# A change to a kernel

A Trainium2 kernel in raw Bass. Each change is traced through the code before it is run; then its result is given, and at the end why.

## The inputs

From the reference program:

~~~python
kernel_name = 'mk_macaron_d1_jaxref_r8_6e96cd'
~~~

The reference program's inputs, by name, type and shape:

~~~text
L0_attn_x: float32 [4, 1024, 256]
L0_attn_WQ: float32 [2048, 256]
L0_attn_bQ: float32 [2048]
L0_attn_WK: float32 [512, 256]
L0_attn_bK: float32 [512]
L0_attn_WV: float32 [512, 256]
L0_attn_bV: float32 [512]
L0_attn_proj: float32 [2048, 256]
L0_ffn_w_gate_router: float32 [8, 256]
L0_ffn_w_gate_proj: float32 [8, 96, 256]
L0_ffn_w_up_proj: float32 [8, 96, 256]
L0_ffn_w_down_proj: float32 [8, 256, 96]
~~~

## The kernel

This version passes the check below. Parts that the changes do not touch are left out, as marked.

~~~python
from contextlib import ExitStack
import numpy as np
import concourse.bass as bass
from concourse import mybir
F32 = mybir.dt.float32
F32R = mybir.dt.float32r
BF16 = mybir.dt.bfloat16
U32 = mybir.dt.uint32
ALU = mybir.AluOpType
ACT = mybir.ActivationFunctionType
AX = mybir.AxisListType
P = 128
B, T, D = 4, 1024, 256
KD = D // P
TILES = B * T // P
E, FE = 8, 96
F = E * FE
FB = F // P
CT = 4
CN = CT * P
CHUNKS = TILES // CT
HS, NH, NG = 128, 16, 4
R = NH // NG
QT = T // P
EPS = 1e-5
MASKED = -3.0e38
def need(eng, sem, value):
    if isinstance(value, int) and value <= 0:
        return
    eng.wait_ge(sem, value)
class Chain:
    def __init__(self, nc, eng, sem, base, spare):
        self.nc, self.eng, self.sem, self.base, self.spare, self.n = nc, eng, sem, base, spare, 0
    def link(self, ins):
        self.n += 1
        ins.then_inc(self.sem, 1)
    def settle(self):
        self.eng.wait_ge(self.sem, self.base + self.n)
    def settle_first(self):
        self.settle()
        self.nc.vector.memset(self.spare, 0.0)
def load_table(nc, act, warm, function):
    act.wait_ge(warm["set"], 1)
    nc.scalar.activation(warm["out"], warm["in"], function)
def split_terms(hi_a, lo_a, hi_b, lo_b):
    return [(hi_a, hi_b), (hi_a, lo_b), (lo_a, hi_b)]
def as_f32(ap):
    return ap.bitcast(F32)
def prep_buffers(sb):
    return {
        "stats": sb("stats", [P, CT, 6]), "mv": sb("mv", [P, CT, 2]), "veps": sb("veps", [P, CT]),
        "rstd": sb("rstd", [P, CT]), "xn": sb("xn", [P, CT, D]),
        "xt_hi": sb("xt_hi", [P, 2, KD, CN], F32R), "xt_lo": sb("xt_lo", [P, 2, KD, CN], F32R),
        "lg_t": sb("lg_t", [2 * E, CN]), "lg": sb("lg", [P, CT, E]),
        "top": sb("top", [P, CT, 8]), "top_i": sb("top_i", [P, CT, 8], U32), "top_f": sb("top_f", [P, CT, 2]),
        "gap": sb("gap", [P, CT]), "th": sb("th", [P, CT]), "spare": sb("spare", [P, 1]),
        "prob": sb("prob", [P, CT, 2]), "one1": sb("one1", [P, CT, E]), "one2": sb("one2", [P, CT, E]),
        "wtok": sb("wtok", [P, CT, E]), "wsp": sb("wsp", [P, CT, 2, E], F32R),
        "wt": sb("wt", [2 * E, 2, CN], F32R),
    }
class Prep:
    VSTEPS = 7
    def __init__(self, nc, x, consts, w, buf, sem, x_in=None):
        self.nc, self.x, self.consts, self.w, self.x_in = nc, x, consts, w, x_in
        self.buf = buf
        self.stats_done, self.rstd_done, self.xn_done = sem("stats_done"), sem("rstd_done"), sem("xn_done")
        self.xt_made, self.xt_hi_done, self.xt_lo_done = sem("xt_made"), sem("xt_hi_done"), sem("xt_lo_done")
        self.lg_made, self.lg_t_done, self.lg_tok_made = sem("lg_made"), sem("lg_t_done"), sem("lg_tok_made")
        self.gap_done, self.th_done, self.prob_done = sem("gap_done"), sem("th_done"), sem("prob_done")
        self.one_done, self.wstep, self.wsp_done = sem("one_done"), sem("wstep"), sem("wsp_done")
        self.wt_made, self.wt_done = sem("wt_made"), sem("wt_done")
        self.consts_set = sem("consts_set")
        self.statstep, self.vstep, self.pstep = sem("statstep"), sem("vstep"), sem("pstep")
    def rstd_of(self, pool, c):
        nc, buf = self.nc, self.buf
        pool.wait_ge(self.stats_done, c + 1)
        nc.gpsimd.tensor_tensor(buf["veps"][:, :], buf["mv"][:, :, 1], self.consts["eps"][:, :],
                                ALU.add).then_inc(self.pstep, 1)
        pool.wait_ge(self.pstep, c + 1)
        nc.gpsimd.tensor_tensor(buf["rstd"][:, :], buf["veps"][:, :], self.consts["mhalf"][:, :],
                                ALU.pow).then_inc(self.rstd_done, 1)
    def token_weights(self, pool, c):
        tt, buf = self.nc.gpsimd.tensor_tensor, self.buf
# ... lines 84 to 92 left out
        pool.wait_ge(self.wstep, steps * (c + 1))
        tt(wsp[:, :, 1, :], wtok[:, :, :], as_f32(wsp[:, :, 0, :]), ALU.subtract).then_inc(self.wsp_done, 1)
    def xt_high(self, act, c, par, k, bank):
        act.wait_ge(self.xt_made, KD * c + k + 1)
        self.nc.scalar.activation(self.buf["xt_hi"][:, par, k, :], bank, ACT.Copy).then_inc(self.xt_hi_done, 1)
    def logits_out(self, act, c, bank):
        act.wait_ge(self.lg_made, c + 1)
        self.nc.scalar.activation(self.buf["lg_t"][:, :], bank[0:2 * E, :], ACT.Copy).then_inc(self.lg_t_done, 1)
    def pair_weights(self, act, c):
        buf, copy = self.buf, self.nc.scalar.activation
        act.wait_ge(self.gap_done, c + 1)
        copy(buf["th"][:, :], buf["gap"][:, :], ACT.Tanh, scale=0.5).then_inc(self.th_done, 1)
        act.wait_ge(self.th_done, c + 1)
        copy(buf["prob"][:, :, 0], buf["th"][:, :], ACT.Copy, bias=0.25, scale=0.25)
        copy(buf["prob"][:, :, 1], buf["th"][:, :], ACT.Copy, bias=0.25, scale=-0.25).then_inc(self.prob_done, 1)
    def weights_out(self, act, c, par, bank):
        act.wait_ge(self.wt_made, c + 1)
        self.nc.scalar.activation(self.buf["wt"][:, par, :], bank[0:2 * E, :], ACT.Copy).then_inc(self.wt_done, 1)
    def statistics(self, dve, c):
        nc, buf = self.nc, self.buf
        if self.x_in is not None:
            dve.wait_ge(self.x_in, 16 * (c + 1))
        chain = Chain(nc, dve, self.statstep, CT * c, buf["spare"][:, :])
        for k in range(CT):
            chain.link(nc.vector.bn_stats(buf["stats"][:, k, :], self.x[:, c * CT + k, :]))
        chain.settle_first()
        for k in range(CT):
            last = nc.vector.bn_aggr(buf["mv"][:, k, :], buf["stats"][:, k, :])
        last.then_inc(self.stats_done, 1)
    def normalise(self, dve, c):
        buf = self.buf
        dve.wait_ge(self.rstd_done, c + 1)
        need(dve, self.xt_made, KD * c)
        for k in range(CT):
            last = self.nc.vector.tensor_scalar(buf["xn"][:, k, :], self.x[:, c * CT + k, :], buf["mv"][:, k, 0:1],
                                                buf["rstd"][:, k:k + 1], ALU.subtract, ALU.mult)
        last.then_inc(self.xn_done, 1)
    def xt_low(self, dve, c, par, k, bank):
        dve.wait_ge(self.xt_hi_done, KD * c + k + 1)
        self.nc.vector.tensor_tensor(self.buf["xt_lo"][:, par, k, :], bank, as_f32(self.buf["xt_hi"][:, par, k, :]),
                                     ALU.subtract).then_inc(self.xt_lo_done, 1)
    def top_two(self, dve, c, bank):
        nc, buf = self.nc, self.buf
        lg, top, top_i = buf["lg"], buf["top"], buf["top_i"]
        chain = Chain(nc, dve, self.vstep, self.VSTEPS * c, buf["spare"][:, :])
        dve.wait_ge(self.lg_tok_made, c + 1)
        chain.link(nc.vector.tensor_copy(lg[:, :, :], bank[:, 0:CT * E].rearrange("p (k e) -> p k e", e=E)))
        chain.settle_first()
        for k in range(CT):
            chain.link(nc.vector.max(top[:, k, :], lg[:, k, :]))
        chain.settle()
        nc.vector.tensor_tensor(buf["gap"][:, :], top[:, :, 0], top[:, :, 1], ALU.subtract).then_inc(self.gap_done, 1)
        for k in range(CT):
            last = nc.vector.max_index(top_i[:, k, :], top[:, k, :], lg[:, k, :])
        chain.link(last)
        chain.settle()
        chain.link(nc.vector.tensor_copy(buf["top_f"][:, :, :], top_i[:, :, 0:2]))
        chain.settle()
        i8 = self.consts["iota"][:, :].rearrange("p (k e) -> p k e", e=E)
        for r in range(2):
            last = nc.vector.tensor_tensor(buf[f"one{r + 1}"][:, :, :], i8,
                                           buf["top_f"][:, :, r:r + 1].broadcast_to([P, CT, E]), ALU.is_equal)
        last.then_inc(self.one_done, 1)
        assert chain.n == self.VSTEPS
    def transposes(self, pe, c, k, bank):
        pe.wait_ge(self.xn_done, c + 1)
        if k > 0:
            pe.wait_ge(self.xt_lo_done, KD * c + k)
        self.transpose(c, k, bank)
    def transpose(self, c, k, bank):
        for t in range(CT):
            last = self.nc.tensor.transpose(bank[:, t * P:(t + 1) * P], self.buf["xn"][:, t, k * P:(k + 1) * P],
                                            self.consts["ident"][:, :])
        last.then_inc(self.xt_made, 1)
    def logits(self, pe, c, par, bank):
        pe.wait_ge(self.xt_lo_done, KD * (c + 1))
        terms = [(k, self.buf[xt]) for xt in ("xt_hi", "xt_lo") for k in range(KD)]
        for i, (k, xt) in enumerate(terms):
            last = self.nc.tensor.matmul(bank[0:2 * E, :], self.w["rt"][:, k, :], xt[:, par, k, :],
                                         start=i == 0, stop=i == len(terms) - 1)
        last.then_inc(self.lg_made, 1)
    def logits_by_token(self, pe, c, bank):
        pe.wait_ge(self.lg_t_done, c + 1)
        for t in range(CT):
            last = self.nc.tensor.matmul(bank[:, t * E:(t + 1) * E], self.buf["lg_t"][:, t * P:(t + 1) * P],
                                         self.consts["pair"][:, :], start=True, stop=True)
        last.then_inc(self.lg_tok_made, 1)
    def weights_by_feature(self, pe, c, bank):
        pe.wait_ge(self.wsp_done, c + 1)
        for t in range(CT):
            last = self.nc.tensor.transpose(bank[0:2 * E, t * P:(t + 1) * P],
                                            as_f32(self.buf["wsp"][:, t, :, :]).rearrange("p a e -> p (a e)"),
                                            self.consts["ident"][:, :])
        last.then_inc(self.wt_made, 1)
def moe_phase(nc, name, x, consts, w, banks, prep, warm, load=None, store=None, fold=None, after=None):
    put_off = fold is None
    ident, sel, pair, iota = consts["ident"], consts["sel"], consts["pair"], consts["iota"]
    with ExitStack() as ctx:
        def sb(n, shape, dt=F32):
            return ctx.enter_context(nc.sbuf_tensor(f"{name}_{n}", shape, dt))
        def sem(n):
            return ctx.enter_context(nc.semaphore(f"{name}_{n}"))
        xt_hi, xt_lo, wt = prep.buf["xt_hi"], prep.buf["xt_lo"], prep.buf["wt"]
# ... lines 196 to 202 left out
        wb_ps, dn_ps, misc_ps = banks["q"][0][:, :], [banks["q"][1], banks["q"][2]], banks["q"][3][:, :]
# ... lines 204 to 208 left out
        if load is not None:
# ... lines 210 to 212 left out
            raw_sel = sb("raw_sel", [2 * E, FB, P], BF16)
# ... lines 214 to 226 left out
            GATE_READY, UP_READY, DN_READY = 1 + KD, 1 + 2 * KD, 2 + 2 * KD
        if load is not None or store is not None:
            @block.sync
            def _(sp):
                if load is not None:
                    for c in range(CHUNKS):
                        sp.dma_start(x[:, c * CT:(c + 1) * CT, :], load["x"][:, c * CT:(c + 1) * CT, :]).then_inc(x_in, 16)
                        if c == 0:
                            sp.dma_start(ident[:, :], load["ident"]).then_inc(id_in, 16)
                        sp.wait_ge(x_in, 16 * (c + 1))
                    for n in ("ident_b", "mask_b"):
# ... lines 238 to 246 left out
                if store is not None:
                    stores = [(c * CT, CT) for c in range(CHUNKS - 1)] + [(t, 1) for t in range(TILES - CT, TILES)]
                    for t, n in stores:
                        sp.wait_ge(dn_free, t + n + 2)
                        sp.dma_start(store["out"][:, t:t + n, :], x[:, t:t + n, :]).then_inc(store["sem"], 16)
                    sp.wait_ge(store["sem"], 16 * len(stores))
        @block.gpsimd
        def _(pool):
# ... lines 255 to 280 left out
        def _(act):
            if load is not None:
# ... lines 283 to 285 left out
                for k in range(KD):
                    act.dma_start(raw_gu[:, k, F:2 * F], load["w_up"][:, k, :]).then_inc(up_in[k], 16)
                act.dma_start(pair[:, :], load["pair"]).then_inc(small_in, 16)
                act.dma_start(iota[:, :], load["iota"]).then_inc(small_in, 16)
                act.dma_start(raw_sel[:, :, :], load["sel"]).then_inc(small_in, 16)
                act.dma_start(raw_dn[:, :, :], load["w_down"]).then_inc(dn_in, 16)
                load_table(nc, act, warm, ACT.Silu)
                def weight_high(n):
                    arrived, raw, high, _ = parts[n]
                    act.wait_ge(arrived, 16)
                    nc.scalar.activation(high, raw, ACT.Copy).then_inc(whigh, 1)
            def silu(c, fb):
                n = c * FB + fb
                act.wait_ge(gate_made, n + 1)
                need(act, gu_done, n - 1)
                nc.scalar.activation(sg[:, fb % 2, :], gate_ps[fb % 2], ACT.Silu).then_inc(silu_done, 1)
            def hi(c, par, fb):
                act.wait_ge(hid_done, c * FB + fb + 1)
                nc.scalar.activation(h_hi[:, par, fb, :], hid[:, fb % 2, :], ACT.Copy).then_inc(hi_done, 1)
            def chunk(c, par, last, first=False):
                if load is None or not first:
                    silu(c, 0)
                    if first:
                        prep.xt_high(act, c + 1, 1 - par, 0, misc_ps)
                    silu(c, 1)
                    hi(c, par, 0)
                    if first:
                        prep.xt_high(act, c + 1, 1 - par, 1, misc_ps)
                    hi(c, par, 1)
                if not last and not first:
                    prep.xt_high(act, c + 1, 1 - par, 0, misc_ps)
                    prep.xt_high(act, c + 1, 1 - par, 1, misc_ps)
                silu(c, 2)
                if not last:
                    prep.logits_out(act, c + 1, misc_ps)
                hi(c, par, 2)
                silu(c, 3)
                hi(c, par, 3)
                silu(c, 4)
                if not last:
                    prep.pair_weights(act, c + 1)
                hi(c, par, 4)
                silu(c, 5)
                if not last:
                    prep.weights_out(act, c + 1, 1 - par, misc_ps)
                hi(c, par, 5)
            if load is not None:
                for n in range(GATE_READY):
                    weight_high(n)
                prep.xt_high(act, 0, 0, 0, misc_ps)
                prep.xt_high(act, 0, 0, 1, banks["q"][0][:, :])
                for n in range(GATE_READY, UP_READY):
                    weight_high(n)
                prep.logits_out(act, 0, misc_ps)
                silu(0, 0)
                act.wait_ge(small_in, 16 * 3)
                nc.scalar.activation(sel[:, :, :], raw_sel[:, :, :], ACT.Copy).then_inc(sel_done, 1)
                prep.pair_weights(act, 0)
                silu(0, 1)
                prep.weights_out(act, 0, 0, misc_ps)
                prep.xt_high(act, 1, 1, 0, misc_ps)
                hi(0, 0, 0)
                prep.xt_high(act, 1, 1, 1, misc_ps)
                hi(0, 0, 1)
                weight_high(UP_READY)
            chunk(0, 0, False, first=True)
            with act.Fori(0, (CHUNKS - 2) // 2) as j:
                chunk(2 * j + 1, 1, False)
                chunk(2 * j + 2, 0, False)
            chunk(CHUNKS - 1, 1, True)
            if fold is not None:
                fold.act(act)
                load_table(nc, act, warm, ACT.Exp)
        @block.vector
        def _(dve):
            if load is not None:
                def weight_low(n):
                    _, raw, high, low_part = parts[n]
                    dve.wait_ge(whigh, n + 1)
                    nc.vector.tensor_tensor(low_part, raw, as_f32(high), ALU.subtract).then_inc(wlow, 1)
            def gate_up(c, fb):
                n = c * FB + fb
                dve.wait_ge(silu_done, n + 1)
                dve.wait_ge(up_made, n + 1)
                nc.vector.tensor_tensor(gu[:, fb % 2, :], sg[:, fb % 2, :], up_ps[fb % 2], ALU.mult).then_inc(gu_done, 1)
            def weigh(c, fb):
                n = c * FB + fb
                dve.wait_ge(wb_made, n + 1)
                dve.wait_ge(gu_done, n + 1)
                nc.vector.tensor_tensor(hid[:, fb % 2, :], gu[:, fb % 2, :], wb_ps, ALU.mult).then_inc(hid_done, 1)
            def low(c, par, fb):
                n = c * FB + fb
                dve.wait_ge(hi_done, n + 1)
                nc.vector.tensor_tensor(h_lo[:, par, fb, :], hid[:, fb % 2, :], as_f32(h_hi[:, par, fb, :]),
                                        ALU.subtract).then_inc(lo_done, 1)
            def residual(c, k):
                dve.wait_ge(dn_made, CT * c + k + 1)
                nc.vector.tensor_tensor(x[:, c * CT + k, :], dn_ps[k % 2][:, 0:D], x[:, c * CT + k, :],
                                        ALU.add).then_inc(dn_free, 1)
            def chunk(c, par, first, last):
                opened = first and load is not None
                if not last and not first:
                    prep.statistics(dve, c + 1)
                if not opened:
                    gate_up(c, 0)
                if not first:
                    low(c - 1, 1 - par, FB - 1)
                weigh(c, 0)
                if first:
                    prep.xt_low(dve, c + 1, 1 - par, 0, misc_ps)
                elif not last:
                    prep.normalise(dve, c + 1)
                gate_up(c, 1)
                low(c, par, 0)
                weigh(c, 1)
                if first:
                    prep.xt_low(dve, c + 1, 1 - par, 1, misc_ps)
                low(c, par, 1)
                if opened:
                    weight_low(UP_READY)
                for k in range(CT):
                    if not first and not (put_off and last and k >= CT - KD):
                        residual(c - 1, k)
                    if not last and not first and k % (CT // KD) == 0:
                        prep.xt_low(dve, c + 1, 1 - par, k // (CT // KD), misc_ps)
                gate_up(c, 2)
                weigh(c, 2)
                gate_up(c, 3)
                low(c, par, 2)
                weigh(c, 3)
                if not last:
                    prep.top_two(dve, c + 1, misc_ps)
                gate_up(c, 4)
                low(c, par, 3)
                weigh(c, 4)
                gate_up(c, 5)
                low(c, par, 4)
                weigh(c, 5)
            nc.vector.memset(prep.buf["spare"][:, :], 0.0).then_inc(dn_free, 2)
            if load is not None:
                prep.statistics(dve, 0)
                prep.normalise(dve, 0)
                for n in range(GATE_READY):
                    weight_low(n)
                prep.xt_low(dve, 0, 0, 0, misc_ps)
                prep.xt_low(dve, 0, 0, 1, banks["q"][0][:, :])
                for n in range(GATE_READY, UP_READY):
                    weight_low(n)
                prep.statistics(dve, 1)
                dve.wait_ge(small_in, 16 * 3)
                prep.top_two(dve, 0, misc_ps)
                gate_up(0, 0)
                prep.normalise(dve, 1)
            chunk(0, 0, True, False)
            with dve.Fori(0, (CHUNKS - 2) // 2) as j:
                chunk(2 * j + 1, 1, False, False)
                chunk(2 * j + 2, 0, False, False)
            chunk(CHUNKS - 1, 1, False, True)
            low(CHUNKS - 1, 1, FB - 1)
            if fold is not None:
                after.statistics(dve, 0)
                after.normalise(dve, 0)
                fold.dve(dve)
            else:
                for k in range(CT - KD, CT):
                    residual(CHUNKS - 2, k)
            for k in range(CT):
                residual(CHUNKS - 1, k)
        @block.tensor
        def _(pe):
            def product(out, block_of, par):
                terms = [(k, a, b) for a, b in split_terms("gu_hi", "gu_lo", xt_hi, xt_lo) for k in range(KD)]
                for i, (k, a, b) in enumerate(terms):
                    last = nc.tensor.matmul(out, w[a][:, k, block_of], b[:, par, k, :],
                                            start=i == 0, stop=i == len(terms) - 1)
                return last
            def gate(c, par, fb):
                need(pe, silu_done, c * FB + fb - 1)
                product(gate_ps[fb % 2], slice(fb * P, (fb + 1) * P), par).then_inc(gate_made, 1)
            def up(c, par, fb):
                need(pe, gu_done, c * FB + fb - 1)
                product(up_ps[fb % 2], slice(F + fb * P, F + (fb + 1) * P), par).then_inc(up_made, 1)
            def weight(c, par, fb):
                need(pe, hid_done, c * FB + fb)
                if fb == 0:
                    pe.wait_ge(prep.wt_done, c + 1)
                nc.tensor.matmul(wb_ps, sel[:, fb, :], wt[:, par, :], start=True, stop=True).then_inc(wb_made, 1)
            def down(c, par, t):
                if t == 0:
                    pe.wait_ge(lo_done, FB * (c + 1))
                    if load is not None and isinstance(c, int) and c == 0:
                        pe.wait_ge(wlow, DN_READY)
                pe.wait_ge(dn_free, CT * c + t + 1)
                terms = [(fb, a, b) for fb in range(FB) for a, b in split_terms(h_hi, h_lo, "dn_hi", "dn_lo")]
                for i, (fb, a, b) in enumerate(terms):
                    last = nc.tensor.matmul(dn_ps[t % 2][:, 0:D], a[:, par, fb, t * P:(t + 1) * P], w[b][:, fb, :],
                                            start=i == 0, stop=i == len(terms) - 1)
                last.then_inc(dn_made, 1)
            def hidden(c, par, fb):
                gate(c, par, fb)
                up(c, par, fb)
                weight(c, par, fb)
            def chunk(c, par, first, last):
                if not (first and load is not None):
                    hidden(c, par, 0)
                if first:
                    prep.transposes(pe, c + 1, 0, misc_ps)
                if not (first and load is not None):
                    hidden(c, par, 1)
                else:
                    weight(c, par, 1)
                if first:
                    prep.transposes(pe, c + 1, 1, misc_ps)
                for t in range(CT):
                    if not first and not (put_off and last and t >= CT - KD):
                        down(c - 1, 1 - par, t)
                    if not last and not first and t % (CT // KD) == 0:
                        prep.transposes(pe, c + 1, t // (CT // KD), misc_ps)
                hidden(c, par, 2)
                if not last:
                    prep.logits(pe, c + 1, 1 - par, misc_ps)
                hidden(c, par, 3)
                if not last:
                    prep.logits_by_token(pe, c + 1, misc_ps)
                hidden(c, par, 4)
                hidden(c, par, 5)
                if not last:
                    prep.weights_by_feature(pe, c + 1, misc_ps)
            if load is not None:
                pe.wait_ge(id_in, 16)
                pe.wait_ge(prep.xn_done, 1)
                prep.transpose(0, 0, misc_ps)
                prep.transpose(0, 1, banks["q"][0][:, :])
                pe.wait_ge(wlow, GATE_READY)
                prep.logits(pe, 0, 0, misc_ps)
                gate(0, 0, 0)
                pe.wait_ge(small_in, 16 * 3)
                prep.logits_by_token(pe, 0, misc_ps)
                pe.wait_ge(wlow, UP_READY)
                up(0, 0, 0)
                gate(0, 0, 1)
                up(0, 0, 1)
                prep.weights_by_feature(pe, 0, misc_ps)
                pe.wait_ge(sel_done, 1)
                weight(0, 0, 0)
            chunk(0, 0, True, False)
            with pe.Fori(0, (CHUNKS - 2) // 2) as j:
                chunk(2 * j + 1, 1, False, False)
                chunk(2 * j + 2, 0, False, False)
            chunk(CHUNKS - 1, 1, False, True)
            if fold is not None:
                pe.wait_ge(att_in, 16 * 9)
                pe.wait_ge(folded, 3 * (R - 1))
                fold.pe(pe, ((silu_done, CHUNKS * FB), (gu_done, CHUNKS * FB)))
                pe.wait_ge(hid_done, CHUNKS * FB)
                pe.wait_ge(after.xn_done, 1)
                for k, bank in enumerate(first_transposes_banks(banks)):
                    after.transpose(0, k, bank)
            if put_off:
                for t in range(CT - KD, CT):
                    down(CHUNKS - 2, 0, t)
            for t in range(CT):
                down(CHUNKS - 1, 1, t)
class Fold:
    VW = D + 2
    def __init__(self, nc, aw, banks, sb, sem):
        self.nc, self.aw, self.banks = nc, aw, banks
        VW = self.VW
        self.a_hi, self.a_lo = sb("a_hi", [P, KD, D], F32R), sb("a_lo", [P, KD, D], F32R)
        self.b_hi, self.b_lo = sb("b_hi", [P, KD, VW], F32R), sb("b_lo", [P, KD, VW], F32R)
        self.b_f = sb("b_f", [P, KD, VW])
        self.y_bias, self.v_bias = sb("y_bias", [P, KD]), sb("v_bias", [P, D + 1])
        self.made, self.high, self.pad = sem("fold_made"), sem("fold_high"), sem("fold_pad")
    def pe(self, pe, used):
        def group(out, pairs):
            for n, (a, b) in enumerate(pairs):
                last = self.nc.tensor.matmul(out, a, b, start=n == 0, stop=n == len(pairs) - 1)
            return last
        wq, wk, wv, proj, bq, bk, bv = (self.aw[n] for n in ("wq", "wk", "wv", "proj", "bq", "bk", "bv"))
        gs = range(NG)
        s0, s1, q3 = self.banks["s"][0], self.banks["s"][1], self.banks["q"][3]
        blocks = [slice(m * P, (m + 1) * P) for m in range(KD)]
        for m, d in enumerate(blocks):
            last = group(q3[:, m * D:(m + 1) * D], [(wq[:, g, d], wk[:, g, :]) for g in gs])
        last.then_inc(self.made, 1)
        for gates_and_ups_read in used:
            pe.wait_ge(*gates_and_ups_read)
        for m, d in enumerate(blocks):
            group(s0[:, m * CN:m * CN + D], [(wv[:, g, d], proj[:, g, :]) for g in gs])
            last = group(s0[:, m * CN + D:m * CN + D + 1], [(wq[:, g, d], bk[:, g:g + 1]) for g in gs])
        last.then_inc(self.made, 1)
        for m, d in enumerate(blocks):
            group(s1[:, D + 1 + m:D + 2 + m], [(wk[:, g, d], bq[:, 0, g:g + 1]) for g in gs])
        group(s1[:, 0:D], [(bv[:, g:g + 1].broadcast_to([P, P]), proj[:, g, :]) for g in gs])
        group(s1[:, D:D + 1], [(bq[:, 0, g:g + 1].broadcast_to([P, P]), bk[:, g:g + 1]) for g in gs]).then_inc(self.made, 1)
    def act(self, act):
        q3 = self.banks["q"][3][:, :].rearrange("p (m n) -> p m n", m=KD)
        s0 = self.banks["s"][0][:, :].rearrange("p (m n) -> p m n", m=KD)
        copy = self.nc.scalar.activation
        act.wait_ge(self.made, 1)
        copy(self.a_hi[:, :, :], q3, ACT.Copy).then_inc(self.high, 1)
        act.wait_ge(self.made, 2)
        copy(self.b_f[:, :, 0:D], s0[:, :, 0:D], ACT.Copy, scale=HS ** -0.5).then_inc(self.high, 1)
        copy(self.b_f[:, :, D:D + 1], s0[:, :, D:D + 1], ACT.Copy).then_inc(self.high, 1)
        act.wait_ge(self.high, 3)
        act.wait_ge(self.pad, 1)
        copy(self.b_hi[:, :, :], self.b_f[:, :, :], ACT.Copy).then_inc(self.high, 1)
    def dve(self, dve):
        q3 = self.banks["q"][3][:, :].rearrange("p (m n) -> p m n", m=KD)
# ... lines 595 to 604 left out
        vector.tensor_tensor(self.b_lo[:, :, :], self.b_f[:, :, :], as_f32(self.b_hi[:, :, :]), ALU.subtract)
def first_transposes_banks(banks):
    return [banks["q"][0][:, :], banks["s"][1][:, CN:]]
def attention_phase(nc, x, consts, fold, banks, warm, first, prep):
    ident = consts["ident"]
    STEPS = B * QT
    AHEAD = CT
    VW = fold.VW
    RING = (QT + AHEAD) // CT
    VR = QT + 2
    a_hi, a_lo, b_hi, b_lo, y_bias, v_bias = fold.a_hi, fold.a_lo, fold.b_hi, fold.b_lo, fold.y_bias, fold.v_bias
    groups = [(i + CT) // CT for i in range(QT)]
    GROUPS = sum(groups)
    def group0(g):
        return g // QT * GROUPS + sum(groups[:g % QT])
    def place(t):
        return t // CT % RING, slice(t % CT * P, (t % CT + 1) * P)
    with ExitStack() as ctx:
        def sb(n, shape, dt=F32):
            return ctx.enter_context(nc.sbuf_tensor(f"att_{n}", shape, dt))
        def sem(n):
            return ctx.enter_context(nc.semaphore(f"att_{n}"))
        stats, mv = sb("stats", [P, 2, 6]), sb("mv", [P, 2, 2])
        veps, rstd = sb("veps", [P, 2]), sb("rstd", [P, 2])
        xn = sb("xn", [P, 2, D])
        xt_hi, xt_lo = sb("xt_hi", [P, RING, KD, CN], F32R), sb("xt_lo", [P, RING, KD, CN], F32R)
        yt_hi, yt_lo = sb("yt_hi", [P, 2, KD, 2 * P], F32R), sb("yt_lo", [P, 2, KD, 2 * P], F32R)
        v_f = sb("v_f", [P, 2, D])
        v_hi, v_lo = sb("v_hi", [P, VR, D], F32R), sb("v_lo", [P, VR, D], F32R)
        shift = sb("shift", [P, STEPS])
        neg_max, bias = sb("neg_max", [P, 2]), sb("bias", [P, 2])
        prob = sb("prob", [P, 2, T])
        total, inv = sb("total", [P, 2]), sb("inv", [P, 2])
        pt_hi, pt_lo = sb("pt_hi", [P, QT, P], F32R), sb("pt_lo", [P, QT, P], F32R)
        first.buf = {**first.buf, "xt_hi": xt_hi, "xt_lo": xt_lo}
        s_ps, pt_ps = banks["s"], banks["q"][0:2]
        pv_ps = banks["q"][2][:, 0:D]
        v_ps = banks["q"][3]
        def before_ps(g):
            return s_ps[(g + 1) % 2][:, CN:]
        def other_pt(g):
            return groups[(g - 1) % QT] == 1
        def t_ps(t):
            g = t - AHEAD
            bank = before_ps(g) if g % 2 == 0 else pt_ps[group0(g) % 2] if other_pt(g) else v_ps
            return bank[:, 0:D]
        def y_ps(p, m):
            return before_ps(2 * p - 1)[:, m * 2 * P:(m + 1) * 2 * P]
        first_banks = first_transposes_banks(banks)
        prep_bank = v_ps[:, :]
        prep_banks = [prep_bank, before_ps(STEPS - 2)]
        stats_made, stats_done, rstd_done, xn_done = (sem(n) for n in ("stats_made", "stats_done", "rstd_done", "xn_done"))
        pstep = sem("pstep")
        t_made, xt_hi_done, xt_lo_done = sem("t_made"), sem("xt_hi_done"), sem("xt_lo_done")
        y_made, y_hi_done, y_lo_done = sem("y_made"), sem("y_hi_done"), sem("y_lo_done")
        v_made, shift_done, v_f_done, v_hi_done, v_done = (sem(n) for n in ("v_made", "shift_done", "v_f_done", "v_hi_done", "v_done"))
        s_made, max_done, bias_done, exp_done = sem("s_made"), sem("max_done"), sem("bias_done"), sem("exp_done")
        pt_made, pt_hi_done, pt_lo_done = sem("pt_made"), sem("pt_hi_done"), sem("pt_lo_done")
        inv_done, pv_made, x_done = sem("inv_done"), sem("pv_made"), sem("x_done")
        def early(g):
            return 0 < g % QT <= CT
        block = ctx.enter_context(nc.Block())
        @block.gpsimd
        def _(pool):
            def rstd_of(t):
                n = t - CT
                pool.wait_ge(stats_done, n + 1)
                nc.gpsimd.tensor_tensor(veps[:, n % 2:n % 2 + 1], mv[:, n % 2, 1:2], consts["eps"][:, 0:1], ALU.add).then_inc(pstep, 1)
                pool.wait_ge(pstep, n + 1)
                need(pool, xn_done, n - 1)
                nc.gpsimd.tensor_tensor(rstd[:, n % 2:n % 2 + 1], veps[:, n % 2:n % 2 + 1], consts["mhalf"][:, 0:1],
                                        ALU.pow).then_inc(rstd_done, 1)
            def v_low(t):
                pool.wait_ge(v_hi_done, t + 1)
                nc.gpsimd.tensor_tensor(v_lo[:, t % VR, :], v_f[:, t % 2, :], as_f32(v_hi[:, t % VR, :]),
                                        ALU.subtract).then_inc(v_done, 1)
            rstd_of(CT)
            v_low(0)
# ... lines 683 to 692 left out
        def _(act):
            def xt_high(t):
                four, cols = place(t)
                act.wait_ge(t_made, t - CT + 1)
                nc.scalar.activation(xt_hi[:, four, :, cols], t_ps(t).rearrange("p (k c) -> p k c", k=KD),
                                     ACT.Copy).then_inc(xt_hi_done, 1)
            def y_high(p):
                act.wait_ge(y_made, p + 1)
                for m in range(KD):
                    last = nc.scalar.activation(yt_hi[:, p % 2, m, :], y_ps(p, m), ACT.Identity,
                                                bias=y_bias[:, m:m + 1])
                last.then_inc(y_hi_done, 1)
            def v_high(t):
                act.wait_ge(v_f_done, t + 1)
                nc.scalar.activation(v_hi[:, t % VR, :], v_f[:, t % 2, :], ACT.Copy).then_inc(v_hi_done, 1)
            def exps(g):
                n = (g % QT + 1) * P
                act.wait_ge(bias_done, g + 1)
                need(act, inv_done, g - 1)
                nc.scalar.activation(prob[:, g % 2, 0:n], s_ps[g % 2][:, 0:n], ACT.Exp, bias=bias[:, g % 2:g % 2 + 1],
                                     accum_out=total[:, g % 2:g % 2 + 1]).then_inc(exp_done, 1)
            def pt_high(g, r):
                k = min(CT, g % QT + 1 - r * CT)
                G = group0(g) + r
                act.wait_ge(pt_made, G + 1)
                nc.scalar.activation(pt_hi[:, r * CT:r * CT + k, :].rearrange("p k c -> p (k c)"),
                                     pt_ps[G % 2][:, 0:k * P], ACT.Copy).then_inc(pt_hi_done, 1)
            for k in range(KD):
                first.xt_high(act, 0, 0, k, first_banks[k])
            v_high(0)
            y_high(0)
            for g in range(STEPS + 1):
                if g == STEPS - 1:
                    prep.logits_out(act, 0, prep_bank)
                if early(g) and g + AHEAD < STEPS:
                    xt_high(g + AHEAD)
                if g > 0:
                    for r in range(groups[(g - 1) % QT]):
                        pt_high(g - 1, r)
                if not early(g):
                    if g + 1 < STEPS:
                        v_high(g + 1)
                    if g == STEPS - 1:
                        prep.pair_weights(act, 0)
                if g % 2 and g + 1 < STEPS:
                    y_high((g + 1) // 2)
                if early(g):
                    v_high(g + 1)
                elif g + AHEAD < STEPS:
                    xt_high(g + AHEAD)
                if g == STEPS - 2:
                    for k in range(KD):
                        prep.xt_high(act, 0, 0, k, prep_banks[k])
                if g < STEPS:
                    exps(g)
# ... lines 748 to 750 left out
        def _(dve):
            def statistics(t):
                n = t - CT
                need(dve, rstd_done, n - 1)
                nc.vector.bn_stats(stats[:, n % 2, :], x[:, t, :]).then_inc(stats_made, 1)
                dve.wait_ge(stats_made, n + 1)
                nc.vector.bn_aggr(mv[:, n % 2, :], stats[:, n % 2, :]).then_inc(stats_done, 1)
            def normalise(t):
                n = t - CT
                dve.wait_ge(rstd_done, n + 1)
                need(dve, t_made, n - 1)
                nc.vector.tensor_scalar(xn[:, n % 2, :], x[:, t, :], mv[:, n % 2, 0:1], rstd[:, n % 2:n % 2 + 1],
                                        ALU.subtract, ALU.mult).then_inc(xn_done, 1)
            def xt_low(t):
                four, cols = place(t)
                dve.wait_ge(xt_hi_done, t - CT + 1)
                nc.vector.tensor_tensor(xt_lo[:, four, :, cols], t_ps(t).rearrange("p (k c) -> p k c", k=KD),
                                        as_f32(xt_hi[:, four, :, cols]), ALU.subtract).then_inc(xt_lo_done, 1)
            def y_low(p):
                dve.wait_ge(y_hi_done, p + 1)
                for m in range(KD):
                    last = nc.vector.scalar_tensor_tensor(yt_lo[:, p % 2, m, :], y_ps(p, m),
                                                          y_bias[:, m:m + 1], as_f32(yt_hi[:, p % 2, m, :]),
                                                          ALU.add, ALU.subtract)
                last.then_inc(y_lo_done, 1)
            def v_value(t):
                dve.wait_ge(v_made, t + 1)
                need(dve, v_done, t - 1)
                nc.vector.tensor_tensor(shift[:, t:t + 1], v_ps[:, D:D + 1], v_bias[:, D:D + 1],
                                        ALU.add).then_inc(shift_done, 1)
                nc.vector.tensor_tensor(v_f[:, t % 2, :], v_ps[:, 0:D], v_bias[:, 0:D], ALU.add).then_inc(v_f_done, 1)
            def maximum(g):
                i = g % QT
                dve.wait_ge(s_made, g + 1)
                nc.vector.tensor_reduce(neg_max[:, g % 2:g % 2 + 1], s_ps[g % 2][:, 0:(i + 1) * P], AX.X, ALU.max,
                                        negate=True).then_inc(max_done, 1)
            def exp_bias(g):
                dve.wait_ge(max_done, g + 1)
                dve.wait_ge(shift_done, g + 1)
                c = shift[:, g:g + 1]
                nc.vector.tensor_scalar(bias[:, g % 2:g % 2 + 1], neg_max[:, g % 2:g % 2 + 1], c, c,
                                        ALU.subtract, ALU.add).then_inc(bias_done, 1)
            def pt_low(g, r):
                k = min(CT, g % QT + 1 - r * CT)
                G = group0(g) + r
                dve.wait_ge(pt_hi_done, G + 1)
                blocks = slice(r * CT, r * CT + k)
                nc.vector.tensor_tensor(pt_lo[:, blocks, :].rearrange("p k c -> p (k c)"), pt_ps[G % 2][:, 0:k * P],
                                        as_f32(pt_hi[:, blocks, :]).rearrange("p k c -> p (k c)"),
                                        ALU.subtract).then_inc(pt_lo_done, 1)
            def inverse(g):
                dve.wait_ge(exp_done, g + 1)
                nc.vector.reciprocal(inv[:, g % 2:g % 2 + 1], total[:, g % 2:g % 2 + 1]).then_inc(inv_done, 1)
            def residual(g):
                dve.wait_ge(pv_made, g + 1)
                dve.wait_ge(inv_done, g + 1)
                nc.vector.scalar_tensor_tensor(x[:, g, :], pv_ps, inv[:, g % 2:g % 2 + 1], x[:, g, :],
                                               ALU.mult, ALU.add).then_inc(x_done, 1)
            for k in range(KD):
                first.xt_low(dve, 0, 0, k, first_banks[k])
            statistics(CT)
            v_value(0)
            y_low(0)
            normalise(CT)
            statistics(CT + 1)
            for g in range(STEPS + 1):
                if g + 1 < STEPS and not early(g):
                    v_value(g + 1)
                if early(g):
                    if g + AHEAD < STEPS:
                        xt_low(g + AHEAD)
                    if g > 1:
                        residual(g - 2)
                if g > 0:
                    for r in range(groups[(g - 1) % QT]):
                        pt_low(g - 1, r)
                if early(g):
                    v_value(g + 1)
                if g == STEPS - CT:
                    prep.statistics(dve, 0)
                if g == STEPS - CT + 1:
                    prep.normalise(dve, 0)
                if g == STEPS - 2:
                    prep.statistics(dve, 1)
# ... lines 835 to 840 left out
                if g + AHEAD + 1 < STEPS:
                    normalise(g + AHEAD + 1)
                if g % 2 and g + 1 < STEPS:
                    y_low((g + 1) // 2)
# ... lines 845 to 861 left out
        def _(pe):
            def group(out, pairs):
                for n, (a, b) in enumerate(pairs):
                    last = nc.tensor.matmul(out, a, b, start=n == 0, stop=n == len(pairs) - 1)
                return last
            def transposes(t):
                n, g = t - CT, t - AHEAD
                if g % 2 and other_pt(g):
                    need(pe, pt_lo_done, group0(g) - 1)
                elif g % 2:
                    pe.wait_ge(v_f_done, g + 2)
                else:
                    need(pe, exp_done, g - early(g))
                pe.wait_ge(xn_done, n + 1)
                for k in range(KD):
                    last = nc.tensor.transpose(t_ps(t)[:, k * P:(k + 1) * P], xn[:, n % 2, k * P:(k + 1) * P], ident[:, :])
                last.then_inc(t_made, 1)
            def y(p):
                need(pe, exp_done, 2 * p - 1)
                need(pe, xt_lo_done, 2 * p + 2 - CT)
                four, _ = place(2 * p)
                cols = slice(2 * p % CT * P, (2 * p % CT + 2) * P)
                for m in range(KD):
                    pairs = [(a[:, k, m * P:(m + 1) * P], t[:, four, k, cols])
                             for a, t in split_terms(a_hi, a_lo, xt_hi, xt_lo) for k in range(KD)]
                    last = group(y_ps(p, m), pairs)
                last.then_inc(y_made, 1)
            def v(t):
                four, cols = place(t)
                need(pe, v_f_done, t)
                need(pe, xt_lo_done, min((t - 1) // 2 * 2, STEPS - CT))
                pairs = [(a[:, four, k, cols], w[:, k, :])
                         for a, w in split_terms(xt_hi, xt_lo, b_hi, b_lo) for k in range(KD)]
                group(v_ps[:, 0:VW], pairs).then_inc(v_made, 1)
            def scores(g):
# ... lines 897 to 902 left out
                for c0 in range(0, n, CN):
                    width = min(CN, max(n - c0, 2 * P))
                    four, _ = place(g - i + c0 // P)
                    pairs = [(a[:, g // 2 % 2, k, here], t[:, four, k, 0:width])
                             for a, t in split_terms(yt_hi, yt_lo, xt_hi, xt_lo) for k in range(KD)]
                    for m, (q, keys) in enumerate(pairs):
                        nc.tensor.matmul(s_ps[g % 2][:, c0:c0 + width], q, keys, start=m == 0, stop=False,
                                         skip_group_check=True)
                last = nc.tensor.matmul(s_ps[g % 2][:, n - P:n], consts["ident_b"][:, :], consts["mask_b"][:, :],
                                        start=False, stop=True, skip_group_check=True)
                last.then_inc(s_made, 1)
            def prob_transposes(g):
                i = g % QT
                pe.wait_ge(exp_done, g + 1)
                need(pe, xt_lo_done, min(g + 1, STEPS - CT))
                for r in range(groups[i]):
                    G = group0(g) + r
                    need(pe, pt_lo_done, G - 1)
                    for k in range(r * CT, min(i + 1, (r + 1) * CT)):
                        last = nc.tensor.transpose(pt_ps[G % 2][:, (k - r * CT) * P:(k - r * CT + 1) * P],
                                                   prob[:, g % 2, k * P:(k + 1) * P], ident[:, :])
                    last.then_inc(pt_made, 1)
            def values(g):
                i = g % QT
                need(pe, x_done, g)
                pe.wait_ge(v_done, g + 1)
                for k in range(i + 1):
                    if k % CT == 0:
                        pe.wait_ge(pt_lo_done, group0(g) + k // CT + 1)
                    slot = (g - i + k) % VR
                    for m, (p, w) in enumerate(split_terms(pt_hi, pt_lo, v_hi, v_lo)):
                        last = nc.tensor.matmul(pv_ps, p[:, k, :], w[:, slot, :], start=k + m == 0,
                                                stop=k == i and m == 2)
                last.then_inc(pv_made, 1)
            pe.wait_ge(first.xt_lo_done, KD)
            v(0)
            y(0)
            for g in range(STEPS):
                if g == STEPS - 1:
                    prep.logits(pe, 0, 0, prep_bank)
                if g + 1 < STEPS:
                    v(g + 1)
                if early(g) and g + AHEAD < STEPS:
                    transposes(g + AHEAD)
                if g > 0:
                    prob_transposes(g - 1)
                if g == STEPS - 1:
                    prep.logits_by_token(pe, 0, prep_bank)
                if g % 2 and g + 1 < STEPS:
                    y((g + 1) // 2)
                if not early(g) and g + AHEAD < STEPS:
                    transposes(g + AHEAD)
                if g == STEPS - 2:
                    pe.wait_ge(v_f_done, STEPS)
                    for k in range(KD):
                        prep.transpose(0, k, prep_banks[k])
                scores(g)
                if g > 0:
                    values(g - 1)
            prob_transposes(STEPS - 1)
            prep.weights_by_feature(pe, 0, prep_bank)
            values(STEPS - 1)
def build(nc, a, out):
    with ExitStack() as ctx:
        def sb(n, shape, dt=F32):
            return ctx.enter_context(nc.sbuf_tensor(n, shape, dt))
        x = sb("x", [P, TILES, D])
        consts = {
            "ident": sb("ident", [P, P]),
            "sel": sb("sel", [2 * E, FB, P], F32R),
            "pair": sb("pair", [2 * E, E]),
            "iota": sb("iota", [P, CT * E]),
# ... lines 975 to 1006 left out
        banks = {
            "s": [ctx.enter_context(nc.psum_tensor(f"s{i}", [P, T], F32)) for i in range(2)],
            "q": [ctx.enter_context(nc.psum_tensor(f"q{i}", [P, CN], F32)) for i in range(4)],
        }
        def sem(n):
            return ctx.enter_context(nc.semaphore(n))
        warm_in, warm_out = sb("warm_in", [P, 1]), sb("warm_out", [P, 1])
        warm = {"in": warm_in[:, :], "out": warm_out[:, :], "set": sem("warm_set")}
        buf = prep_buffers(sb)
        fold = Fold(nc, aw, banks, sb, sem)
        moe1_prep, first, moe2_prep = (Prep(nc, x, consts, w, buf, lambda s, n=n: sem(f"{n}_{s}"), x_in)
                                       for n, x_in in (("prep1", sem("x_in")), ("first", None), ("prep2", None)))
# ... lines 1019 to 1022 left out
def kernel(**inputs):
# ... lines 1024 to 1028 left out
    sel = (experts[None, :] == (np.arange(2 * E) % E)[:, None]).astype(np.float32)
    arrays = {
# ... lines 1031 to 1041 left out
        "pair": np.tile(np.eye(E, dtype=np.float32), (2, 1)),
        "iota": np.tile(np.arange(E, dtype=np.float32), (P, CT)),
# ... lines 1044 to 1047 left out
    for name, value in arrays.items():
        value = np.ascontiguousarray(value)
        in_map[f"in_{name}"] = value
        a[name] = nc.dram_tensor(f"in_{name}", value.shape, mybir.dt.from_np(value.dtype), kind="ExternalInput").ap()
    out = nc.dram_tensor("out", (B, T, D), F32, kind="ExternalOutput").ap()
# ... lines 1053 to 1056 left out
~~~

## The check

Each version is built for the chip and then run in the instruction-level simulator with its race detector on. The run must end, and the outputs must be finite and agree with the reference within bounds. A version can fail by a data race, a semaphore race, a deadlock, NaN or inf, wrong values, a read of memory that it has not written, or a refusal by the build. The simulator fills memory that was never written with NaN and refuses most reads of bytes that still belong to an earlier tile. The race detector takes semaphore waits and drains, with what follows from them, as order. Queue order serves between TensorE's matmuls and transposes, except in the row-tile case below; on another engine it does not order a compute instruction's write after an earlier compute instruction's read, whatever the distance. It also counts as data races, when nothing orders them, two engines on one PSUM bank and 32-partition quadrant, reads included; two matmuls from different row tiles of one tiling mode into one bank and quadrant; and two Pool instructions in which different Q7 cores both read or both write the same 16 partitions, the cores being counted from each operand's start partition. A wait on an engine's compute instruction covers its earlier compute instructions. Most reads of SBUF or PSUM bytes last written under another tensor's name are refused, padding included.

## Change 1, to the kernel above

~~~diff
--- before.py
+++ after.py
@@ -23,6 +23,7 @@
 R = NH // NG
 QT = T // P
 EPS = 1e-5
+WARM_UP = 14
 MASKED = -3.0e38
 def need(eng, sem, value):
     if isinstance(value, int) and value <= 0:
@@ -336,10 +337,10 @@
                 prep.xt_high(act, 0, 0, 1, banks["q"][0][:, :])
                 for n in range(GATE_READY, UP_READY):
                     weight_high(n)
+                act.wait_ge(small_in, 16 * 3)
+                nc.scalar.activation(sel[:, :, :], raw_sel[:, :, :], ACT.Copy).then_inc(sel_done, 1)
                 prep.logits_out(act, 0, misc_ps)
                 silu(0, 0)
-                act.wait_ge(small_in, 16 * 3)
-                nc.scalar.activation(sel[:, :, :], raw_sel[:, :, :], ACT.Copy).then_inc(sel_done, 1)
                 prep.pair_weights(act, 0)
                 silu(0, 1)
                 prep.weights_out(act, 0, 0, misc_ps)
@@ -425,17 +426,18 @@
             if load is not None:
                 prep.statistics(dve, 0)
                 prep.normalise(dve, 0)
-                for n in range(GATE_READY):
+                for n in range(GATE_READY - 1):
                     weight_low(n)
                 prep.xt_low(dve, 0, 0, 0, misc_ps)
+                weight_low(GATE_READY - 1)
                 prep.xt_low(dve, 0, 0, 1, banks["q"][0][:, :])
                 for n in range(GATE_READY, UP_READY):
                     weight_low(n)
                 prep.statistics(dve, 1)
                 dve.wait_ge(small_in, 16 * 3)
+                prep.normalise(dve, 1)
                 prep.top_two(dve, 0, misc_ps)
                 gate_up(0, 0)
-                prep.normalise(dve, 1)
             chunk(0, 0, True, False)
             with dve.Fori(0, (CHUNKS - 2) // 2) as j:
                 chunk(2 * j + 1, 1, False, False)
@@ -513,6 +515,8 @@
                     prep.weights_by_feature(pe, c + 1, misc_ps)
             if load is not None:
                 pe.wait_ge(id_in, 16)
+                for _ in range(WARM_UP):
+                    nc.tensor.transpose(dn_ps[0][:, 0:P], ident[:, :], ident[:, :])
                 pe.wait_ge(prep.xn_done, 1)
                 prep.transpose(0, 0, misc_ps)
                 prep.transpose(0, 1, banks["q"][0][:, :])
@@ -539,8 +543,12 @@
                 fold.pe(pe, ((silu_done, CHUNKS * FB), (gu_done, CHUNKS * FB)))
                 pe.wait_ge(hid_done, CHUNKS * FB)
                 pe.wait_ge(after.xn_done, 1)
-                for k, bank in enumerate(first_transposes_banks(banks)):
-                    after.transpose(0, k, bank)
+                for n, bank in enumerate(first_transposes_banks(banks)):
+                    for k in range(KD):
+                        for t in range(2):
+                            last = nc.tensor.transpose(bank[:, (2 * k + t) * P:(2 * k + t + 1) * P],
+                                                       after.buf["xn"][:, 2 * n + t, k * P:(k + 1) * P], ident[:, :])
+                    last.then_inc(after.xt_made, 1)
             if put_off:
                 for t in range(CT - KD, CT):
                     down(CHUNKS - 2, 0, t)
@@ -636,7 +644,6 @@
         prob = sb("prob", [P, 2, T])
         total, inv = sb("total", [P, 2]), sb("inv", [P, 2])
         pt_hi, pt_lo = sb("pt_hi", [P, QT, P], F32R), sb("pt_lo", [P, QT, P], F32R)
-        first.buf = {**first.buf, "xt_hi": xt_hi, "xt_lo": xt_lo}
         s_ps, pt_ps = banks["s"], banks["q"][0:2]
         pv_ps = banks["q"][2][:, 0:D]
         v_ps = banks["q"][3]
@@ -650,7 +657,8 @@
             return bank[:, 0:D]
         def y_ps(p, m):
             return before_ps(2 * p - 1)[:, m * 2 * P:(m + 1) * 2 * P]
-        first_banks = first_transposes_banks(banks)
+        firsts = [(slice(n * 2 * P, (n + 1) * 2 * P), bank.rearrange("p (k c) -> p k c", k=KD))
+                  for n, bank in enumerate(first_transposes_banks(banks))]
         prep_bank = v_ps[:, :]
         prep_banks = [prep_bank, before_ps(STEPS - 2)]
         stats_made, stats_done, rstd_done, xn_done = (sem(n) for n in ("stats_made", "stats_done", "rstd_done", "xn_done"))
@@ -717,8 +725,9 @@
                 act.wait_ge(pt_made, G + 1)
                 nc.scalar.activation(pt_hi[:, r * CT:r * CT + k, :].rearrange("p k c -> p (k c)"),
                                      pt_ps[G % 2][:, 0:k * P], ACT.Copy).then_inc(pt_hi_done, 1)
-            for k in range(KD):
-                first.xt_high(act, 0, 0, k, first_banks[k])
+            for n, (half, bank) in enumerate(firsts):
+                act.wait_ge(first.xt_made, n + 1)
+                nc.scalar.activation(xt_hi[:, 0, :, half], bank, ACT.Copy).then_inc(first.xt_hi_done, 1)
             v_high(0)
             y_high(0)
             for g in range(STEPS + 1):
@@ -806,9 +815,11 @@
                 dve.wait_ge(inv_done, g + 1)
                 nc.vector.scalar_tensor_tensor(x[:, g, :], pv_ps, inv[:, g % 2:g % 2 + 1], x[:, g, :],
                                                ALU.mult, ALU.add).then_inc(x_done, 1)
-            for k in range(KD):
-                first.xt_low(dve, 0, 0, k, first_banks[k])
             statistics(CT)
+            for n, (half, bank) in enumerate(firsts):
+                dve.wait_ge(first.xt_hi_done, n + 1)
+                nc.vector.tensor_tensor(xt_lo[:, 0, :, half], bank, as_f32(xt_hi[:, 0, :, half]),
+                                        ALU.subtract).then_inc(first.xt_lo_done, 1)
             v_value(0)
             y_low(0)
             normalise(CT)
@@ -934,7 +945,7 @@
                         last = nc.tensor.matmul(pv_ps, p[:, k, :], w[:, slot, :], start=k + m == 0,
                                                 stop=k == i and m == 2)
                 last.then_inc(pv_made, 1)
-            pe.wait_ge(first.xt_lo_done, KD)
+            pe.wait_ge(first.xt_lo_done, 1)
             v(0)
             y(0)
             for g in range(STEPS):
@@ -950,6 +961,8 @@
                     prep.logits_by_token(pe, 0, prep_bank)
                 if g % 2 and g + 1 < STEPS:
                     y((g + 1) // 2)
+                if g == 0:
+                    pe.wait_ge(first.xt_lo_done, len(firsts))
                 if not early(g) and g + AHEAD < STEPS:
                     transposes(g + AHEAD)
                 if g == STEPS - 2:
~~~

### Trace

1. Hunks in order.
- `WARM_UP = 14`: a new module constant.
- ACT prologue of the first MoE phase: the `sel` copy, with its `small_in` wait, moves ahead of `logits_out(act, 0, ...)` and `silu(0, 0)`.
- DVE prologue: `weight_low(GATE_READY - 1)` moves after the first `xt_low`; `normalise(dve, 1)` moves ahead of `top_two(dve, 0, ...)`.
- PE prologue: 14 transposes of `ident` into `dn_ps[0][:, 0:P]` (bank q1).
- PE tail of that phase: the transposes for `after` are regrouped by token pair per bank (q0 and the upper half of s1).
- Attention: the `first.buf` override goes; `firsts` holds (column slice, bank view) pairs; ACT and DVE write xt_hi and xt_lo by token half; DVE `statistics(CT)` now comes first.
- Attention PE: the first wait falls from `KD` to 1, and a wait for 2 is added at g == 0.

2. The `sel` move. ACT waits `small_in` 48. The printed DMAs of pair, iota and sel are issued earlier on ACT, so the wait depends only on transfers. PE needs `sel_done` before `weight(0, 0, 0)`, and the increment still rides on the copy. `logits_out` waits `lg_made` 1, from PE logits that wait on `wlow` 3 and `xt_lo_done` 2. All ACT work feeding those (`weight_high` 0..2, two `xt_high`) stays earlier. PE's next step after logits is `gate(0, 0, 0)`, which needs nothing from the copy. The move only delays.

3. The `weight_low` order. `GATE_READY = 1 + KD` = 3, so DVE runs n = 0, 1, then `xt_low` k = 0, then n = 2. Can `xt_low` block while PE waits for `wlow` 3? `xt_low` waits `xt_hi_done` 1, ACT waits `xt_made` 1, and PE issues both transposes before `pe.wait_ge(wlow, GATE_READY)`. There is no cycle. The increments of `wlow` keep the order 0, 1, 2, so a count of 3 still means all three parts.

4. `normalise(dve, 1)` ahead of `top_two(dve, 0)`. It waits `rstd_done` 2 and `xt_made` 2. The second comes from the two opening transposes, so the xn overwrite follows PE's reads. `rstd_done` 2 comes from Pool `rstd_of(pool, 1)`, which waits `stats_done` 2, set by `statistics(dve, 1)` just before. mv from `bn_aggr` is therefore seen through Pool's wait.
Could Pool run `token_weights(pool, 0)` first? That would need `one_done` from `top_two(0)`, now behind this wait, and would hang. Pool's prologue lies in the omitted lines 255 to 280, so this cannot be closed from the print. The old DVE order already issued `statistics(dve, 1)` before `top_two(dve, 0)`, which fits a Pool order with `rstd_of(1)` first, but proves nothing.

5. Effects of the earlier `xn_done` 2. Might `prep.transposes(pe, 1, 0, misc_ps)` now overwrite q3 while ACT reads it? Its only wait is `xn_done` 2, met sooner than before. However PE first passes `weight(0, 0, 0)`, where fb == 0 waits `prep.wt_done` 1, set by ACT's `weights_out`, the last reader of q3 for chunk 0. DVE's read of q3 in `top_two` precedes `one_done`. `weights_by_feature` waits `wsp_done`, the end of the token weights, whose inputs come from that selection. With `weigh` following `gate_up` directly, `dve.wait_ge(gu_done, n + 1)` orders the gu read. The `spare` memset in `top_two` follows `chain.settle()` on vstep 1, which covers the older memset of `statistics(1)`.

6. Warm-up transposes. They follow `pe.wait_ge(id_in, 16)`, so `ident` is loaded. fp32 is read from SBUF and written to PSUM as fp32, 128 columns of 512 in q1. The Trainium skill states that matmuls start and complete in program order on TensorE, so 14 writes to one place, all on the same row tile, and the later `down` into it are ordered. No other printed access touches q1 before `down(0, 0, 0)`, which starts with `start=i == 0` and overwrites. No reader sees the dummy result.

7. Regrouped tail transposes. For n = 0, q0 receives (k, t): (0,0) at columns 0:128, (0,1) at 128:256, (1,0) at 256:384, (1,1) at 384:512, from xn tokens 0 and 1. For n = 1, the s1 upper bank receives tokens 2 and 3. Each `last.then_inc(after.xt_made, 1)` sits in the n loop, so counts 1 and 2 mean one whole bank each. The guards remain: `hid_done` 48 frees q0 from `wb_ps` readers, `after.xn_done` 1 supplies xn, and the silu and gu waits in `fold.pe` free the s banks. `ident` is a local of `moe_phase`, and `after.buf["xn"]` is the shared buffer that `after.normalise` writes.

8. Views in attention. The rearrange with k = 2 makes each bank [P, 2, 256]: k picks the feature half, c = t*128 + token. `xt_hi[:, 0, :, half]` is [P, 2, 256], with half 0:256 or 256:512. Tokens 2n and 2n+1 land in columns n*256 onward, the layout that `place(t)` gives for tiles 0..3 in ring slot 0. The two loops fill all 512 columns of both k. The dropped override leaves `first.buf` on the prep buffers, and the printed `first.xt_high` and `first.xt_low` calls were its only users here.

9. The lowered wait. PE passes at `xt_lo_done` 1. `v(0)` reads columns 0:128; `y(0)` reads `slice(0, 2 * P)`; at g = 0, `v(1)` reads 128:256. All lie in half 0. The low write waited for `xt_hi_done` 1, so the high half is covered too. Half 1 is first read by `v(2)` at g = 1, after `pe.wait_ge(first.xt_lo_done, len(firsts))`.

10. Banks while half 1 is in flight. ACT and DVE read s1 upper. PE writes q3 (`v`) and `y_ps(0, m)` = `before_ps(-1)`, which is s0 upper. No overlap. `transposes(4)` writes `before_ps(0)`, exactly s1 upper, and the new wait stands just before it. The first probability transposes into q0 come at g = 1. ACT on half 1 and DVE on half 0 use different banks. Fold's reads of q3, s0 and s1 precede the first DVE low, whose increment covers earlier DVE work and, through `xt_hi_done`, earlier ACT work.

11. `statistics(CT)` first on DVE. It has no wait at n = 0, reads `x[:, 4, :]`, and writes att_stats and att_mv. Tile 4 was updated by `residual(1, 0)`, long followed by `dn_free` and `dn_made` exchanges. Might the fresh buffers reuse phase-one memory still being read? DVE ended that phase with the last `residual`, which waits for all `dn_made`, and its `low` calls waited for all `hi_done`; PE and ACT use of printed phase-local buffers is covered. The aggregate follows `stats_made` 1.

12. Progress in attention. DVE issues both first lows before `v_value(0)`; ACT issues both first highs before `v_high(0)`. PE's `v(1)` waits `v_f_done` 1, fed by `v_made` 1 from `v(0)`, which needs only count 1. The wait for 2 depends on no later PE work. No cycle.

13. Weighing. No race or wrong layout appears in the printed lines. The riskiest new access is `transposes(4)` into s1 upper, closed by the added `len(firsts)` wait. The remaining doubt is Pool's unseen prologue order against the earlier `normalise(dve, 1)`, which could only hang. The forecast is a pass.

Verdict before the run: it passes the check (chance of passing: 84 in 100).

### Result

The version passed the check.

## Why change 1 passed

A near version failed with a data race:

~~~text
PsumBankConflict: PSUM bank conflict (core 0): DVE READ(q0) and the earlier Activation READ(q0) both use PSUM bank 4, partitions 0-31, and nothing orders them: the earlier instruction is Activation instruction #177 and engine DVE is only synchronized with Activation instructions through #175.
Prior Instruction I-2271 : ACT Activation wait:S[first_xt_made]>=1 out=[dt.float32r@att_xt_hi_set+256:[[3072, 128], [1, 256]]] in=[dt.float32@q0_set+256:[[512, 128], [1, 256]], 0, 1, 0] func=ActivationFunctionType.Copy  update:S[first_xt_hi_done]++1
[cut]
~~~

From that version to this one (the hunks that bear on the fault; 2 others are left out):

~~~diff
--- before.py
+++ after.py
@@ -544,6 +544,10 @@
                 pe.wait_ge(hid_done, CHUNKS * FB)
                 pe.wait_ge(after.xn_done, 1)
-                for k, bank in enumerate(first_transposes_banks(banks)):
-                    after.transpose(0, k, bank)
+                for n, bank in enumerate(first_transposes_banks(banks)):
+                    for k in range(KD):
+                        for t in range(2):
+                            last = nc.tensor.transpose(bank[:, (2 * k + t) * P:(2 * k + t + 1) * P],
+                                                       after.buf["xn"][:, 2 * n + t, k * P:(k + 1) * P], ident[:, :])
+                    last.then_inc(after.xt_made, 1)
             if put_off:
                 for t in range(CT - KD, CT):
@@ -654,6 +658,6 @@
         def y_ps(p, m):
             return before_ps(2 * p - 1)[:, m * 2 * P:(m + 1) * 2 * P]
-        first_banks = first_transposes_banks(banks)
-        halves = [slice(0, 2 * P), slice(2 * P, CN)]
+        firsts = [(slice(n * 2 * P, (n + 1) * 2 * P), bank.rearrange("p (k c) -> p k c", k=KD))
+                  for n, bank in enumerate(first_transposes_banks(banks))]
         prep_bank = v_ps[:, :]
         prep_banks = [prep_bank, before_ps(STEPS - 2)]
@@ -722,8 +726,7 @@
                 nc.scalar.activation(pt_hi[:, r * CT:r * CT + k, :].rearrange("p k c -> p (k c)"),
                                      pt_ps[G % 2][:, 0:k * P], ACT.Copy).then_inc(pt_hi_done, 1)
-            for half in halves:
-                for k in range(KD):
-                    act.wait_ge(first.xt_made, k + 1)
-                    nc.scalar.activation(xt_hi[:, 0, k, half], first_banks[k][:, half], ACT.Copy).then_inc(first.xt_hi_done, 1)
+            for n, (half, bank) in enumerate(firsts):
+                act.wait_ge(first.xt_made, n + 1)
+                nc.scalar.activation(xt_hi[:, 0, :, half], bank, ACT.Copy).then_inc(first.xt_hi_done, 1)
             v_high(0)
             y_high(0)
@@ -814,11 +817,9 @@
                                                ALU.mult, ALU.add).then_inc(x_done, 1)
             statistics(CT)
-            for n, half in enumerate(halves):
-                if n:
-                    v_value(0)
-                for k in range(KD):
-                    dve.wait_ge(first.xt_hi_done, n * KD + k + 1)
-                    nc.vector.tensor_tensor(xt_lo[:, 0, k, half], first_banks[k][:, half], as_f32(xt_hi[:, 0, k, half]),
-                                            ALU.subtract).then_inc(first.xt_lo_done, 1)
+            for n, (half, bank) in enumerate(firsts):
+                dve.wait_ge(first.xt_hi_done, n + 1)
+                nc.vector.tensor_tensor(xt_lo[:, 0, :, half], bank, as_f32(xt_hi[:, 0, :, half]),
+                                        ALU.subtract).then_inc(first.xt_lo_done, 1)
+            v_value(0)
             y_low(0)
             normalise(CT)
~~~

The easiest place to break is ScalarE and VectorE splitting the same four-tile transposes. The message supplies the rule, and the Trainium skill's PSUM page agrees: two engines may not be in one bank and 32-partition quadrant together, reads included, even at disjoint columns.

In the near version a bank held one feature half `k`, while the loops walked token halves: `first_banks[k][:, half]`. Each bank was therefore copied by two ACT instructions. The named one, I-2271, reads `q0` from column 256 and writes `att_xt_hi_set+256`: the second half, k = 0. VectorE's read of q0 was synchronized only through ACT #175, and #177 is two instructions later. The VectorE instruction is not named; it is likely the first-half k = 0 subtract, released by `first.xt_hi_done` 1.

In the passing version PE fills bank n with token tiles 2n and 2n+1 for both k. One ACT copy reads the whole bank, and `dve.wait_ge(first.xt_hi_done, n + 1)` precedes the one VectorE read of it. While VectorE reads q0, ACT's next copy reads the upper bank of `s1`. ACT returns to q0 only at `pt_high(0, 0)`, behind PE transposes that follow `pe.wait_ge(first.xt_lo_done, len(firsts))`.

On a chip. No chip run of this version is shown, and a pass in the simulator leaves that open.

The trace in hindsight. The forecast was right. Steps 7 and 10 decided it: one whole bank per `xt_made` count, and "ACT on half 1 and DVE on half 0 use different banks". Step 10 closed that in one sentence, though the near run shows it to be the point where a small variation fails; step 13 named `transposes(4)` as riskiest instead, which its wait does close. Recounted: 8 chunks times 6 blocks gives `hid_done` 48, and `y(0)` and `v(1)` stay within columns 0:256. Step 4 rested on Pool's left-out prologue; the pass settles that the earlier `normalise(dve, 1)` does not hang in the simulator. Step 7 also relied on the unprinted gate and up bank assignment.

To carry over. When a PSUM evacuation shared by ScalarE and VectorE is split into pieces for earlier release, check that each piece is a whole bank; pieces that share one bank and 32-partition quadrant need every read by one engine ordered against the other's, even at disjoint columns.
